# Graph message-passing layer with segment sum, residual and layer norm

A Trainium2 kernel in Tile, and a series of changes to it. Each change is traced through the code, then its result is given.

`windows` walks the 400000 sorted edges in 391 octs of up to eight 128-edge tiles, with three octs per chunk of 24 tiles. GpSimd gathers source rows three octs ahead, TensorE applies both edge layers and sums messages through one-hot matrices, ScalarE applies Silu, and VectorE builds the one-hots and adds each chunk's 112-node window into `agg`. Node updates, layer-norm statistics and stores of all node groups but the last are queued in `todo` and run at the start of chunks once the nodes they need are complete. Rotating pool slots and tracked dependencies order the engines, and program order fixes the order in which the octs' tiles of one tag take their slots. A final test of the windows leaves a count in `badi`, and a positive count makes `general` recompute everything.

## The reference

~~~python
import numpy as np
import jax
import jax.numpy as jnp
def _softmax(x, axis=-1):
    return jax.nn.softmax(x, axis=axis)
def _gelu(x):
    return jax.nn.gelu(x, approximate=True)
def _silu(x):
    return jax.nn.silu(x)
def _sigmoid(x):
    return jax.nn.sigmoid(x)
def _layernorm(x, axis=-1, eps=1e-05):
    m = jnp.mean(x, axis=axis, keepdims=True)
    v = jnp.var(x, axis=axis, keepdims=True)
    return (x - m) / jnp.sqrt(v + eps)
def _scatter_add(tgt, idx, src, axis=0):
    return tgt.at[idx].add(src)
def _segment_sum(src, seg, n):
    return jax.ops.segment_sum(src, seg, n)
kernel_name = 'mk_gnn_resnorm_d1_gnn_r8_304728'
def setup_inputs(seed: int=0):
    np.random.seed(seed)
    _w = jnp.asarray
    def _rec_inputs():
        import jax
        import jax.numpy as jnp
        _gk = jax.random.key(seed)
        x = -0.000202 + 1 * jax.random.normal(jax.random.fold_in(_gk, 1), (12500, 64), jnp.float32)
        src = jax.random.randint(jax.random.fold_in(_gk, 2), (400000,), 0, 12500, jnp.int32)
        dst = jax.random.randint(jax.random.fold_in(_gk, 3), (400000,), 0, 12500, jnp.int32)
        _o = jnp.argsort(dst, stable=True)
        src = src[_o]
        dst = dst[_o]
        edge_attr_16 = 0.000196303 + 1.00016 * jax.random.normal(jax.random.fold_in(_gk, 11), (400000, 16), jnp.float32)
        return (x, src, dst, edge_attr_16)
    x, src, dst, edge_attr_16 = _rec_inputs()
    def _L0_gnn_setup():
        import jax, jax.numpy as jnp
        import numpy as np
        N_NODES = 12500
        N_EDGES = 200000
        HIDDEN = 64
        EDGE_DIM = 16
        key = jax.random.key(seed)
        ks = jax.random.split(key, 9)
        x = jax.random.normal(ks[0], (N_NODES, HIDDEN), dtype=jnp.float32)
        edge_index = jax.random.randint(ks[1], (2, N_EDGES), 0, N_NODES, dtype=jnp.int32)
        edge_attr = jax.random.normal(ks[2], (N_EDGES, EDGE_DIM), dtype=jnp.float32)
        s1 = 1.0 / np.sqrt(HIDDEN * 2 + EDGE_DIM)
        s2 = 1.0 / np.sqrt(HIDDEN)
        s3 = 1.0 / np.sqrt(HIDDEN * 2)
        W1 = jax.random.uniform(ks[3], (HIDDEN * 2 + EDGE_DIM, HIDDEN), jnp.float32, -s1, s1)
        b1 = jax.random.uniform(ks[4], (HIDDEN,), jnp.float32, -s1, s1)
        W2 = jax.random.uniform(ks[5], (HIDDEN, HIDDEN), jnp.float32, -s2, s2)
        b2 = jax.random.uniform(ks[6], (HIDDEN,), jnp.float32, -s2, s2)
        W3 = jax.random.uniform(ks[7], (HIDDEN * 2, HIDDEN), jnp.float32, -s3, s3)
        b3 = jax.random.uniform(ks[8], (HIDDEN,), jnp.float32, -s3, s3)
        return {'x': x, 'edge_index': edge_index, 'edge_attr': edge_attr, 'W1': W1, 'b1': b1, 'W2': W2, 'b2': b2, 'W3': W3, 'b3': b3}
    _L0_gnn_all = _L0_gnn_setup()
    _L0_gnn_in = {k: v for k, v in _L0_gnn_all.items() if k in ('W1', 'b1', 'W2', 'b2', 'W3', 'b3')}
    del _L0_gnn_all
    return {'x': x, 'src': src, 'dst': dst, 'edge_attr_16': edge_attr_16, 'L0_gnn_W1': _L0_gnn_in['W1'], 'L0_gnn_b1': _L0_gnn_in['b1'], 'L0_gnn_W2': _L0_gnn_in['W2'], 'L0_gnn_b2': _L0_gnn_in['b2'], 'L0_gnn_W3': _L0_gnn_in['W3'], 'L0_gnn_b3': _L0_gnn_in['b3']}
def reference(x, src, dst, edge_attr_16, L0_gnn_W1, L0_gnn_b1, L0_gnn_W2, L0_gnn_b2, L0_gnn_W3, L0_gnn_b3):
    import jax
    import jax.numpy as jnp
    def _L0_gnn_ref(x, edge_index, edge_attr, W1, b1, W2, b2, W3, b3):
        import jax, jax.numpy as jnp
        import numpy as np
        N_NODES = 12500
        N_EDGES = 200000
        HIDDEN = 64
        EDGE_DIM = 16
        src, dst = (edge_index[0], edge_index[1])
        m_in = jnp.concatenate([x[src], x[dst], edge_attr], axis=-1)
        h = jax.nn.silu(m_in @ W1 + b1)
        messages = jax.nn.silu(h @ W2 + b2)
        agg = jax.ops.segment_sum(messages, dst, num_segments=x.shape[0])
        node_in = jnp.concatenate([x, agg], axis=-1)
        return jax.nn.silu(node_in @ W3 + b3)
    edge_index = jnp.stack([src, dst])
    x = _layernorm(x + _L0_gnn_ref(x, edge_index, edge_attr_16, L0_gnn_W1, L0_gnn_b1, L0_gnn_W2, L0_gnn_b2, L0_gnn_W3, L0_gnn_b3), axis=-1)
    return x
_drawn_inputs = setup_inputs
def setup_inputs(seed=0):
    import zlib
    import numpy as np
    out = dict(_drawn_inputs(seed))
    spreads = {}
    factors = {}
    for name, (base, spread) in spreads.items():
        noise = np.random.default_rng([zlib.crc32(name.encode()), seed]).standard_normal(out[name].shape)
        drawn = base * np.exp(spread * noise) if base else spread * noise
        out[name] = jnp.asarray(drawn.astype(out[name].dtype))
    for name, factor in factors.items():
        out[name] = (out[name] * factor).astype(out[name].dtype)
    return out
~~~

## The kernel

This version passes the check below.

~~~python
from contextlib import ExitStack
import concourse.bass as bass
import concourse.tile as tile
from concourse import mybir
from concourse.bass import ds
from concourse.masks import make_identity
from concourse._compat import with_exitstack
F32 = mybir.dt.float32
I32 = mybir.dt.int32
AF = mybir.ActivationFunctionType
OP = mybir.AluOpType
AX = mybir.AxisListType
PSUM = bass.MemoryType.PSUM
DRAM = bass.MemoryType.DRAM
ENG = mybir.EngineType
P = 128
G = 4
CT = 24
OT = 8
W = 112
AHEAD = 3
RAW = 12
TABLES = 4
LAG = CT * P // 32
U = 125
NACC = 4
GAHEAD = 2
@with_exitstack
def kernel_body(
    ctx: ExitStack,
    tc: tile.TileContext,
    x: bass.AP,
    xt: bass.AP,
    src_c: bass.AP,
    dst_c: bass.AP,
    dst_row: bass.AP,
    attr_t: bass.AP,
    base: bass.AP,
    w1: bass.AP,
    b1: bass.AP,
    w2: bass.AP,
    b2: bass.AP,
    w3: bass.AP,
    b3: bass.AP,
    out: bass.AP,
    edges: int,
):
    nc = tc.nc
    N, D = x.shape
    const = ctx.enter_context(tc.tile_pool(name="const", bufs=1))
    dram = ctx.enter_context(tc.tile_pool(name="dram", bufs=1, space=DRAM))
    pa = dram.tile([N, D], F32, name="pa")
    badi = const.tile([1, 1], I32, name="badi")
    ident = const.tile([P, P], F32, name="ident")
    make_identity(nc, ident)
    with ExitStack() as inner:
        windows(inner, tc, ident, badi, pa, x, xt, src_c, dst_c, dst_row, attr_t, base, w1, b1, w2, b2, w3, b3, out, edges)
    flag = nc.values_load(badi[0:1, 0:1], min_val=0, max_val=2 * P,
                          skip_runtime_bounds_check_because="a count of partitions")
    with tc.If(flag > 0):
        general(tc, ident, x, xt, src_c, dst_c, dst_row, attr_t, w1, b1, w2, b2, w3, b3, out, edges)
def windows(ctx, tc, ident, badi, pa, x, xt, src_c, dst_c, dst_row, attr_t, base, w1, b1, w2, b2, w3, b3, out, edges):
    nc = tc.nc
    N, D = x.shape
    NP = xt.shape[1]
    A = attr_t.shape[0]
    TILES = edges // P
    NCH = base.shape[1]
    assert W + A == P and N + W <= NP
    const = ctx.enter_context(tc.tile_pool(name="fconst", bufs=1))
    fast = ctx.enter_context(tc.tile_pool(name="fast", bufs=1))
    sc = fast.tile([P, TILES], I32, name="sc")
    nc.sync.dma_start(sc[:, :CT], src_c[:, :CT])
    bi = fast.tile([1, NCH], I32, name="bi")
    nc.sync.dma_start(bi, base)
    dc = fast.tile([P, TILES], I32, name="dc")
    nc.sync.dma_start(dc[:, :CT], dst_c[:, :CT])
    w1ab = const.tile([D, 2, D], F32, name="w1ab")
    nc.sync.dma_start(w1ab, w1[0:2 * D, :].rearrange("(s k) m -> k s m", k=D))
    w1d = const.tile([P, P], F32, name="w1d")
    nc.vector.memset(w1d, 0.0)
    b1s = const.tile([P, 1], F32, name="b1s")
    w2d = const.tile([P, P], F32, name="w2d")
    nc.vector.memset(w2d, 0.0)
    w3s = const.tile([P, D], F32, name="w3s")
    for s in range(2):
        h = slice(s * D, (s + 1) * D)
        nc.scalar.dma_start(w1d[h, h], w1[0:D, :])
        nc.scalar.dma_start(b1s[h, :], b1.rearrange("(k o) -> k o", o=1))
        nc.scalar.dma_start(w2d[h, h], w2)
        nc.scalar.dma_start(w3s[h, :], w3[D:2 * D, :])
    w3x = const.tile([D + 1, D], F32, name="w3x")
    nc.scalar.dma_start(w3x[0:D, :], w3[0:D, :])
    nc.scalar.dma_start(w3x[D:D + 1, :], b3.rearrange("(o k) -> o k", o=1))
    b2r = const.tile([1, OT, D], F32, name="b2r")
    nc.scalar.dma_start(b2r, b2.rearrange("(o i k) -> o i k", o=1, i=1).to_broadcast([1, OT, D]))
    ones = const.tile([1, P], F32, name="ones")
    nc.vector.memset(ones, 1.0)
    onec = const.tile([P, 1], F32, name="onec")
    nc.vector.memset(onec, 1.0)
    zero = const.tile([P, 1], F32, name="zero")
    nc.vector.memset(zero, 0.0)
    pre = ctx.enter_context(tc.tile_pool(name="pre", bufs=2))
    mis = ctx.enter_context(tc.tile_pool(name="mis", bufs=2, space=PSUM))
    XC = 2048
    xqs = {}
    def table(c):
        n = min(4 * P, N - c)
        if c % XC == 0:
            xqs[0] = pre.tile([D, XC], F32, name="xq")
            w = min(XC, NP - c)
            nc.sync.dma_start(xqs[0][:, :w], xt[:, c:c + w])
        ps = mis.tile([P, 4, D], F32, name="mm")
        k = (n + P - 1) // P
        for i in range(k):
            o = c % XC + i * P
            nc.tensor.matmul(ps[:, i, :], xqs[0][:, o:o + P], w1ab[:, 0, :], start=True, stop=True)
        t = pre.tile([P, 4, D], F32, name="t")
        nc.vector.tensor_copy(t[:, :k], ps[:, :k])
        f = n // P
        if f:
            nc.scalar.dma_start(pa[c:c + f * P, :].rearrange("(i p) d -> p i d", p=P), t[:, :f])
        if n % P:
            nc.scalar.dma_start(pa[c + f * P:c + n, :], t[:n % P, f, :])
    agg = fast.tile([P, NP], F32, name="agg")
    bf = fast.tile([1, NCH], F32, name="bf")
    nc.vector.tensor_copy(bf, bi)
    rowi = fast.tile([P, W], I32, name="rowi")
    nc.gpsimd.iota(rowi, pattern=[[1, W]], base=0, channel_multiplier=0)
    row = fast.tile([P, W], F32, name="row")
    nc.vector.tensor_copy(row, rowi)
    coli = fast.tile([P, 1], I32, name="coli")
    nc.gpsimd.iota(coli, pattern=[[0, 1]], base=0, channel_multiplier=1)
    colf = fast.tile([P, 1], F32, name="colf")
    nc.vector.tensor_copy(colf, coli)
    wb = fast.tile([P, NCH], F32, name="wb")
    wps = ctx.enter_context(tc.tile_pool(name="wps", bufs=1, space=PSUM))
    wrow = wps.tile([P, 512], F32, name="wrow")
    wn = wrow[:, 3 * W:3 * W + NCH]
    assert 3 * W + NCH <= 512
    pb = mis.tile([P, NCH], F32, name="mm")
    nc.tensor.matmul(pb, ones, bf, start=True, stop=True)
    nc.vector.tensor_copy(wb, pb)
    nc.vector.tensor_scalar(wn, pb, colf, None, op0=OP.add)
    xw = []
    for k in range(3):
        t = fast.tile([P, D], F32, name=f"xw{k}")
        nc.sync.dma_start(t[W:P, :], w1[2 * D:2 * D + A, :])
        xw.append(t)
    octs = []
    for c in range(NCH):
        t1 = min(TILES, (c + 1) * CT)
        octs += [(c, t, min(OT, t1 - t), t == c * CT, t + OT >= t1) for t in range(c * CT, t1, OT)]
    with tc.tile_pool(name="gat", bufs=AHEAD + 2) as gat, tc.tile_pool(name="hot", bufs=3) as hot, \
            tc.tile_pool(name="work", bufs=2) as work, tc.tile_pool(name="win", bufs=2) as win, \
            tc.tile_pool(name="ps1", bufs=2, space=PSUM) as ps1, \
            tc.tile_pool(name="ps2", bufs=2, space=PSUM) as ps2, \
            tc.tile_pool(name="psa", bufs=1, space=PSUM) as psa, \
            tc.tile_pool(name="nx", bufs=2) as nx, tc.tile_pool(name="nv", bufs=1) as nv:
        got, loaded, made = {}, {}, {}
        winrow, winreg = {}, {}
        sums = psa.tile([P, 2, W], F32, name="pg")
        def gather(o):
            c, t0, n, first, last = octs[o]
            ga = gat.tile([P, OT, D], F32, name="ga")
            if n % 2:
                nc.vector.memset(ga[:, n, :], 0.0)
            for i in range(n):
                nc.gpsimd.indirect_dma_start(
                    out=ga[:, i, :], out_offset=None, in_=x if o < RAW else pa[:, :],
                    in_offset=bass.IndirectOffsetOnAxis(ap=sc[:, t0 + i:t0 + i + 1], axis=0))
            got[o] = ga
        def window(c):
            regs = nc.values_load(bi[0:1, c:c + 1], engines=(ENG.SP, ENG.DVE), min_val=0, max_val=N - 1,
                                  skip_runtime_bounds_check_because="dst names a node")
            winreg[c] = regs
            xr = win.tile([D, W], F32, name="xr")
            nc.sync.dma_start(xr, xt[:, ds(regs, W)])
            pw = mis.tile([P, D], F32, name="mm")
            nc.tensor.matmul(pw[0:W, :], xr, w1ab[:, 1, :], start=True, stop=True)
            nc.vector.tensor_copy(xw[c % 3][0:W, :], pw[0:W, :])
            r = wrow[:, c % 3 * W:(c % 3 + 1) * W]
            nc.vector.tensor_scalar(r, row, wb[:, c:c + 1], None, op0=OP.add)
            winrow[c] = r
        def load(o):
            c, t0, n, first, last = octs[o]
            n2 = n + n % 2
            e = slice(t0 * P, (t0 + n2) * P)
            dr = hot.tile([W, OT * P], I32, name="dr")
            nc.sync.dma_start(dr[:, :n2 * P], dst_row[:, e].to_broadcast([W, n2 * P]))
            oh = hot.tile([P, OT * P], F32, name="oh")
            nc.sync.dma_start(oh[W:P, :n2 * P], attr_t[:, e])
            loaded[o] = dr, oh
        def first_layer(o):
            c, t0, n, first, last = octs[o]
            n2 = n + n % 2
            k = n2 // 2
            ga = got.pop(o)
            dr, oh = loaded.pop(o)
            nc.vector.tensor_tensor(oh[0:W, :n2 * P], dr[:, :n2 * P], wn[0:W, c:c + 1].to_broadcast([W, n2 * P]),
                                    op=OP.is_equal)
            eh = hot.tile([P, OT, W], F32, name="eh")
            nc.vector.tensor_tensor(eh[:, :n], winrow[c][:, None, :].to_broadcast([P, n, W]),
                                    dc[:, t0:t0 + n, None].to_broadcast([P, n, W]), op=OP.is_equal)
            p1 = ps1.tile([P, OT // 2, P], F32, name="p1")
            ohv = oh.rearrange("p (i s e) -> p s i e", s=2, e=P)
            for s in range(2):
                nc.tensor.matmul(p1[s * D:(s + 1) * D, :k], xw[c % 3], ohv[:, s, :k], start=True, stop=False,
                                 skip_group_check=True)
            if o < RAW:
                pt = mis.tile([P, OT // 2, P], F32, name="mm")
                for i in range(k):
                    nc.tensor.matmul(pt[:, i, :], ga[:, 2 * i:2 * i + 2, :].rearrange("p s d -> p (s d)"), ident,
                                     start=True, stop=True)
                xg = work.tile([P, OT // 2, P], F32, name="xg")
                nc.vector.tensor_copy(xg[:, :k], pt[:, :k])
                nc.tensor.matmul(p1[:, :k], w1d, xg[:, :k], start=False, stop=True, skip_group_check=True)
            for i in range(k if o >= RAW else 0):
                nc.tensor.matmul(p1[:, i, :], ga[:, 2 * i:2 * i + 2, :].rearrange("p s d -> p (s d)"), ident,
                                 start=False, stop=(i == k - 1), skip_group_check=True)
            h = work.tile([P, OT // 2, P], F32, name="h")
            nc.scalar.activation(h[:, :k], p1[:, :k], AF.Silu, bias=b1s)
            made[o] = h, eh
        def second_layer(o):
            c, t0, n, first, last = octs[o]
            n2 = n + n % 2
            k = n2 // 2
            h, eh = made.pop(o)
            p2 = ps2.tile([P, OT, D], F32, name="p2")
            nc.tensor.matmul(p2[:, :n2, :], ones, b2r[:, :n2, :], start=True, stop=False, skip_group_check=True)
            for i in range(k):
                nc.tensor.matmul(p2[:, 2 * i:2 * i + 2, :].rearrange("p s d -> p (s d)"), h[:, i, :], w2d,
                                 start=False, stop=(i == k - 1), skip_group_check=True)
            m = work.tile([P, OT, D], F32, name="m")
            nc.scalar.activation(m[:, :n2], p2[:, :n2], AF.Silu)
            made[o] = m, eh
        def add_up(o):
            c, t0, n, first, last = octs[o]
            m, eh = made.pop(o)
            pg = sums[:, c % 2, :]
            for i in range(n):
                s = i % 2
                nc.tensor.matmul(pg[s * D:(s + 1) * D, :], m[:, i, :], eh[:, i, :],
                                 start=(first and i < 2), stop=(last and i >= n - 2), skip_group_check=True)
            if last:
                a = agg[:, ds(winreg[c], W)]
                nc.vector.tensor_tensor(a, a, pg, op=OP.add)
        groups = [(c, min(G * P, N - c)) for c in range(0, N, G * P)]
        NG = len(groups)
        v = nv.tile([P, NG, G, D], F32, name="v")
        mv = nv.tile([P, NG * G, 2], F32, name="mv")
        rstd = nv.tile([P, NG * G], F32, name="rstd")
        eps = nv.tile([P, 1], F32, name="eps")
        xo = [nv.tile([D + 1, G * P], F32, name=f"xo{k}") for k in range(2)]
        def node(q):
            c, n = groups[q]
            p = n // G
            assert p * G == n
            xa = nx.tile([P, G, D], F32, name="xa")
            nc.sync.dma_start(xa[:p], x[c:c + n, :].rearrange("(p i) d -> p i d", i=G))
            xc = xo[q % 2]
            nc.sync.dma_start(xc[0:D, :n], xt[:, c:c + n])
            po = mis.tile([P, G, D], F32, name="mm")
            av = agg[:, c:c + n].rearrange("k (p i) -> k i p", i=G)
            xv = xc[:, :n].rearrange("k (p i) -> k i p", i=G)
            for i in range(G):
                nc.tensor.matmul(po[:p, i, :], xv[:, i], w3x, start=True, stop=False)
                nc.tensor.matmul(po[:p, i, :], av[:, i], w3s, start=False, stop=True)
            z = nx.tile([P, G, D], F32, name="z")
            nc.scalar.activation(z[:p], po[:p], AF.Silu)
            nc.vector.tensor_add(v[:p, q], xa[:p], z[:p])
            st = nx.tile([P, G, 6], F32, name="st")
            for i in range(G):
                nc.vector.bn_stats(st[:p, i, :], v[:p, q, i, :])
                nc.vector.bn_aggr(mv[:p, q * G + i, :], st[:p, i, :])
        def roots(q0, q1):
            r = rstd[:, q0 * G:q1 * G]
            nc.scalar.activation(r, mv[:, q0 * G:q1 * G, 1], AF.Sqrt, bias=eps)
            nc.vector.reciprocal(r, r)
        def store(q):
            c, n = groups[q]
            p = n // G
            for i in range(G):
                j = q * G + i
                nc.vector.tensor_scalar(v[:p, q, i, :], v[:p, q, i, :], mv[:p, j, 0:1], rstd[:p, j:j + 1],
                                        op0=OP.subtract, op1=OP.mult)
            nc.sync.dma_start(out[c:c + n, :].rearrange("(p i) d -> p i d", i=G), v[:p, q])
        STEP = CT * P * N // edges
        due = [-(-(c + n + LAG) // STEP) for c, n in groups]
        RB = 6
        todo = {}
        for q in range(NG):
            if due[q] < NCH:
                todo.setdefault(due[q], []).append(lambda q=q: node(q))
                if q % RB == RB - 1:
                    todo[due[q]].append(lambda q=q: roots(q - RB + 1, q + 1))
                    for r in range(RB):
                        at = min(due[q] + 1 + r // 2, NCH - 1)
                        todo.setdefault(at, []).append(lambda g=q - RB + 1 + r: store(g))
        early = sum(d < NCH for d in due)
        rest = early - early % RB
        NO = len(octs)
        for o in range(min(AHEAD, NO)):
            gather(o)
        window(0)
        load(0)
        load(1)
        tables = list(range(0, N, 4 * P))
        per = -(-len(tables) // TABLES)
        for o in range(NO):
            for c in tables[o * per:(o + 1) * per]:
                table(c)
            if o == 0:
                nc.sync.dma_start(sc[:, CT:], src_c[:, CT:])
                nc.sync.dma_start(dc[:, CT:], dst_c[:, CT:])
            if o == 0:
                for k in range(0, NP, 2048):
                    n = min(2048, NP - k)
                    nc.scalar.activation(agg[:, k:k + n], zero.to_broadcast([P, n]), AF.Copy)
            if o == RAW:
                nc.vector.memset(mv, 1.0)
                nc.vector.memset(eps, 1e-5)
                for t in xo:
                    nc.vector.memset(t[D:D + 1, :], 1.0)
            if o + AHEAD < NO:
                gather(o + AHEAD)
            if o + 2 < NO:
                load(o + 2)
            if o + 2 < NO and octs[o + 2][3]:
                window(octs[o + 2][0])
            first_layer(o)
            if o:
                add_up(o - 1)
            if octs[o][3]:
                for f in todo.get(octs[o][0], []):
                    f()
            second_layer(o)
        off = nv.tile([P, TILES], F32, name="off")
        full = (TILES // CT) * CT
        nc.vector.tensor_tensor(off[:, :full].rearrange("p (c t) -> p c t", t=CT),
                                dc[:, :full].rearrange("p (c t) -> p c t", t=CT),
                                wb[:, :full // CT, None].to_broadcast([P, full // CT, CT]), op=OP.subtract)
        if full < TILES:
            nc.vector.tensor_scalar(off[:, full:], dc[:, full:], wb[:, NCH - 1:NCH], None, op0=OP.subtract)
        evi = nv.tile([P, NCH], I32, name="evi")
        nc.gpsimd.iota(evi, pattern=[[STEP, NCH]], base=0, channel_multiplier=0)
        lag = nv.tile([P, NCH], F32, name="lag")
        nc.vector.tensor_tensor(lag, evi, wb, op=OP.subtract)
        lim = nv.tile([P, 3], F32, name="lim")
        nc.vector.tensor_reduce(lim[:, 0:1], off, AX.X, OP.min)
        nc.vector.tensor_reduce(lim[:, 1:2], off, AX.X, OP.max)
        nc.vector.tensor_reduce(lim[:, 2:3], lag, AX.X, OP.max)
        bad = nv.tile([P, 3], F32, name="bad")
        nc.vector.tensor_scalar(bad[:, 0:1], lim[:, 0:1], 0.0, None, op0=OP.is_lt)
        nc.vector.tensor_scalar(bad[:, 1:2], lim[:, 1:2], float(W - 1), None, op0=OP.is_gt)
        nc.vector.tensor_scalar(bad[:, 2:3], lim[:, 2:3], float(LAG), None, op0=OP.is_gt)
        pc = mis.tile([1, 3], F32, name="mm")
        nc.tensor.matmul(pc, onec, bad, start=True, stop=True)
        bs = nv.tile([1, 1], F32, name="bs")
        nc.vector.tensor_reduce(bs, pc, AX.X, OP.add)
        nc.vector.tensor_copy(badi, bs)
        add_up(NO - 1)
        for q in range(early, NG):
            node(q)
        roots(rest, NG)
        for q in range(rest, NG):
            store(q)
@with_exitstack
def general(ctx, tc, ident, x, xt, src_c, dst_c, dst_row, attr_t, w1, b1, w2, b2, w3, b3, out, edges):
    nc = tc.nc
    N, D = x.shape
    A = attr_t.shape[0]
    turns = edges // (U * P)
    assert turns * U * P == edges
    ROWS = N + P
    dram = ctx.enter_context(tc.tile_pool(name="gdram", bufs=1, space=DRAM))
    const = ctx.enter_context(tc.tile_pool(name="gconst", bufs=1))
    pa = dram.tile([N, D], F32, name="gpa")
    pb = dram.tile([N, D], F32, name="gpb")
    accs = [dram.tile([ROWS, D], F32, name=f"acc{k}") for k in range(NACC)]
    w1ab = const.tile([D, 2, D], F32, name="gw1ab")
    nc.sync.dma_start(w1ab, w1[0:2 * D, :].rearrange("(s k) m -> k s m", k=D))
    w1c = const.tile([A, D], F32, name="w1c")
    nc.sync.dma_start(w1c, w1[2 * D:2 * D + A, :])
    b1c = const.tile([D, 1], F32, name="b1c")
    nc.sync.dma_start(b1c, b1.rearrange("(k o) -> k o", o=1))
    w2b = const.tile([D + 1, D], F32, name="w2b")
    nc.sync.dma_start(w2b[0:D, :], w2)
    nc.sync.dma_start(w2b[D:D + 1, :], b2.rearrange("(o k) -> o k", o=1))
    w3x = const.tile([D, D], F32, name="gw3x")
    nc.sync.dma_start(w3x, w3[0:D, :])
    w3b = const.tile([D + 1, D], F32, name="w3b")
    nc.sync.dma_start(w3b[0:D, :], w3[D:2 * D, :])
    nc.sync.dma_start(w3b[D:D + 1, :], b3.rearrange("(o k) -> o k", o=1))
    before = const.tile([P, P], F32, name="before")
    col = const.tile([P, P], I32, name="col")
    nc.gpsimd.iota(col, pattern=[[1, P]], base=0, channel_multiplier=-1)
    nc.vector.tensor_scalar(before, col, 0.0, None, op0=OP.is_lt)
    spare = const.tile([P, 1], F32, name="spare")
    sparei = const.tile([P, 1], I32, name="sparei")
    nc.gpsimd.iota(sparei, pattern=[[0, 1]], base=N, channel_multiplier=1)
    nc.vector.tensor_copy(spare, sparei)
    ht = []
    for k in range(3):
        h = const.tile([D + 1, G * P], F32, name=f"ht{k}")
        nc.vector.memset(h[D:D + 1, :], 1.0)
        ht.append(h)
    node_groups = [(c, min(G * P, N - c)) for c in range(0, N, G * P)]
    def tiles(c, n):
        return [(i, min(P, n - i * P)) for i in range((n + P - 1) // P)]
    with tc.tile_pool(name="gpre", bufs=3) as pre, tc.tile_pool(name="zero", bufs=1) as zp, \
            tc.tile_pool(name="gpre_ps", bufs=4, space=PSUM) as pps:
        width = ROWS * D // P
        assert width * P == ROWS * D
        zero = zp.tile([P, width], F32, name="zero")
        nc.gpsimd.memset(zero, 0.0)
        for a in accs:
            nc.scalar.dma_start(bass.AP(tensor=a.tensor, offset=a.offset, ap=[[width, P], [1, width]]), zero)
        for c, n in node_groups:
            xc = pre.tile([D, G * P], F32, name="gxc")
            nc.sync.dma_start(xc[:, :n], xt[:, c:c + n])
            ps = pps.tile([P, G, 2 * D], F32, name="gps")
            t = pre.tile([P, G, 2 * D], F32, name="gt")
            for i, p in tiles(c, n):
                nc.tensor.matmul(ps[:p, i, :], xc[:, i * P:i * P + p], w1ab.rearrange("k s m -> k (s m)"),
                                 start=True, stop=True)
                nc.vector.tensor_copy(t[:p, i], ps[:p, i])
                r = slice(c + i * P, c + i * P + p)
                nc.sync.dma_start(pa[r, :], t[:p, i, :D])
                nc.sync.dma_start(pb[r, :], t[:p, i, D:])
    groups = [(t, min(G, U - t)) for t in range(0, U, G)]
    with tc.tile_pool(name="turn", bufs=1) as turn, tc.tile_pool(name="ggat", bufs=GAHEAD + 2) as gat, \
            tc.tile_pool(name="gwork", bufs=2) as work, tc.tile_pool(name="sums", bufs=3) as sums, \
            tc.tile_pool(name="gps1", bufs=2, space=PSUM) as ps1, \
            tc.tile_pool(name="gps2", bufs=2, space=PSUM) as ps2, \
            tc.tile_pool(name="gps3", bufs=2, space=PSUM) as ps3:
        with tc.For_i(0, turns, 1) as it:
            si = turn.tile([P, U], I32, name="si")
            nc.sync.dma_start(si, src_c[:, ds(it * U, U)])
            di = turn.tile([P, U], I32, name="di")
            nc.sync.dma_start(di, dst_c[:, ds(it * U, U)])
            df = turn.tile([P, U], F32, name="df")
            nc.vector.tensor_copy(df, di)
            off = turn.tile([P, U], F32, name="goff")
            nc.vector.tensor_scalar(off, df, spare, -1.0, op0=OP.subtract, op1=OP.mult)
            got, done = {}, {}
            def gather(g):
                t0, n = groups[g]
                ga = gat.tile([P, G, D], F32, name="gga")
                gb = gat.tile([P, G, D], F32, name="gb")
                for i in range(n):
                    for o, table, ix in ((ga, pa, si), (gb, pb, di)):
                        nc.gpsimd.indirect_dma_start(
                            out=o[:, i, :], out_offset=None, in_=table[:, :],
                            in_offset=bass.IndirectOffsetOnAxis(ap=ix[:, t0 + i:t0 + i + 1], axis=0))
                at = gat.tile([A, G * P], F32, name="at")
                e = it * (U * P) + t0 * P
                nc.sync.dma_start(at[:, :n * P], attr_t[:, ds(e, n * P)])
                dr = gat.tile([P, G * P], I32, name="gdr")
                nc.sync.dma_start(dr[:, :n * P], dst_row[:, ds(e, n * P)].to_broadcast([P, n * P]))
                got[g] = ga, gb, at, dr
            def compute(g):
                t0, n = groups[g]
                ga, gb, at, dr = got.pop(g)
                w = n * P
                same = work.tile([P, G, P], F32, name="same")
                nc.vector.tensor_tensor(same[:, :n], dr.rearrange("p (g e) -> p g e", g=G)[:, :n],
                                        df[:, t0:t0 + n, None].to_broadcast([P, n, P]), op=OP.is_equal)
                earlier = work.tile([P, G, P], F32, name="earlier")
                nc.vector.tensor_tensor(earlier[:, :n], same[:, :n],
                                        before[:, None, :].to_broadcast([P, n, P]), op=OP.mult)
                cnt = work.tile([P, G], F32, name="cnt")
                nc.vector.tensor_reduce(cnt[:, :n], earlier[:, :n], AX.X, OP.add)
                move = work.tile([P, G], F32, name="move")
                nc.vector.scalar_tensor_tensor(move[:, :n], cnt[:, :n], 0.0, off[:, t0:t0 + n],
                                               op0=OP.is_gt, op1=OP.mult)
                ix = sums.tile([P, G], I32, name="ix")
                nc.vector.tensor_tensor(ix[:, :n], move[:, :n], df[:, t0:t0 + n], op=OP.add)
                p1 = ps1.tile([D, G * P], F32, name="gp1")
                nc.tensor.matmul(p1[:, :w], w1c, at[:, :w], start=True, stop=False, skip_group_check=True)
                for i in range(n):
                    c = slice(i * P, (i + 1) * P)
                    nc.tensor.matmul(p1[:, c], ga[:, i, :], ident, start=False, stop=False, skip_group_check=True)
                    nc.tensor.matmul(p1[:, c], gb[:, i, :], ident, start=False, stop=(i == n - 1),
                                     skip_group_check=True)
                h = ht[g % len(ht)]
                nc.scalar.activation(h[0:D, :w], p1[:, :w], AF.Silu, bias=b1c)
                p2 = ps2.tile([P, G, D], F32, name="gp2")
                for i in range(n):
                    nc.tensor.matmul(p2[:, i, :], h[:, i * P:(i + 1) * P], w2b, start=True, stop=True)
                m = work.tile([P, G, D], F32, name="gm")
                nc.scalar.activation(m[:, :n], p2[:, :n], AF.Silu)
                p3 = ps3.tile([P, G, D], F32, name="p3")
                for i in range(n):
                    nc.tensor.matmul(p3[:, i, :], same[:, i, :], m[:, i, :], start=True, stop=True)
                s = sums.tile([P, G, D], F32, name="s")
                nc.scalar.copy(s[:, :n], p3[:, :n])
                done[g] = s, ix
            def scatter(g):
                t0, n = groups[g]
                s, ix = done.pop(g)
                for i in range(n):
                    nc.gpsimd.indirect_dma_start(
                        out=accs[(t0 + i) % NACC][:, :],
                        out_offset=bass.IndirectOffsetOnAxis(ap=ix[:, i:i + 1], axis=0),
                        in_=s[:, i, :], in_offset=None, compute_op=OP.add)
            for g in range(min(GAHEAD, len(groups))):
                gather(g)
            for g in range(len(groups)):
                if g + GAHEAD < len(groups):
                    gather(g + GAHEAD)
                compute(g)
                if g:
                    scatter(g - 1)
            scatter(len(groups) - 1)
    with tc.tile_pool(name="ld", bufs=3) as ld, tc.tile_pool(name="nw", bufs=3) as nw, \
            tc.tile_pool(name="np1", bufs=3, space=PSUM) as np1, \
            tc.tile_pool(name="np2", bufs=3, space=PSUM) as np2:
        NG = len(node_groups)
        v = const.tile([P, NG, G, D], F32, name="gv")
        mv = const.tile([P, NG * G, 2], F32, name="gmv")
        nc.vector.memset(mv, 1.0)
        for k, (c, n) in enumerate(node_groups):
            xc = ld.tile([D, G * P], F32, name="gxn")
            nc.sync.dma_start(xc[:, :n], xt[:, c:c + n])
            pt = np1.tile([D, G * P], F32, name="pt")
            po = np2.tile([P, G, D], F32, name="gpo")
            h = ht[k % len(ht)]
            for i, p in tiles(c, n):
                r = slice(c + i * P, c + i * P + p)
                parts = []
                for q in range(NACC):
                    a = ld.tile([P, D], F32, name=f"a{q}")
                    nc.sync.dma_start(a[:p], accs[q][r, :])
                    parts.append(a)
                for q in range(1, NACC):
                    nc.vector.tensor_add(parts[0][:p], parts[0][:p], parts[q][:p])
                e = slice(i * P, i * P + p)
                nc.tensor.transpose(pt[:, e], parts[0][:p, :], ident[:p, :p])
                nc.scalar.copy(h[0:D, e], pt[:, e])
                nc.tensor.matmul(po[:p, i, :], xc[:, e], w3x, start=True, stop=False)
                nc.tensor.matmul(po[:p, i, :], h[:, e], w3b, start=False, stop=True)
                z = nw.tile([P, D], F32, name="gz")
                nc.scalar.activation(z[:p], po[:p, i], AF.Silu)
                nc.scalar.dma_start(v[:p, k, i, :], x[r, :])
                nc.vector.tensor_add(v[:p, k, i, :], v[:p, k, i, :], z[:p])
                st = nw.tile([P, 6], F32, name="gst")
                nc.vector.bn_stats(st[:p], v[:p, k, i, :])
                nc.vector.bn_aggr(mv[:p, k * G + i, :], st[:p])
        rstd = const.tile([P, NG * G], F32, name="grstd")
        eps = const.tile([P, 1], F32, name="geps")
        nc.vector.memset(eps, 1e-5)
        nc.scalar.activation(rstd, mv[:, :, 1], AF.Sqrt, bias=eps)
        nc.vector.reciprocal(rstd, rstd)
        for k, (c, n) in enumerate(node_groups):
            for i, p in tiles(c, n):
                j = k * G + i
                nc.vector.tensor_scalar(v[:p, k, i, :], v[:p, k, i, :], mv[:p, j, 0:1], rstd[:p, j:j + 1],
                                        op0=OP.subtract, op1=OP.mult)
                nc.sync.dma_start(out[c + i * P:c + i * P + p, :], v[:p, k, i, :])
def kernel(x, src, dst, edge_attr_16, L0_gnn_W1, L0_gnn_b1, L0_gnn_W2, L0_gnn_b2, L0_gnn_W3, L0_gnn_b3):
    import numpy as np
    import concourse.bacc as bacc
    from concourse.bass_utils import run_bass_kernel_spmd
    x = np.ascontiguousarray(x)
    n, d = x.shape
    e, a = edge_attr_16.shape
    tiles = e // P
    assert tiles * P == e
    pad = (tiles % 2) * P
    dst = np.asarray(dst)
    arrays = {
        "x": x,
        "xt": np.concatenate([x, np.zeros((P, d), x.dtype)]).T,
        "src_c": np.asarray(src).reshape(tiles, P).T,
        "dst_c": dst.reshape(tiles, P).T,
        "dst_row": np.concatenate([dst, np.full(pad, -1, dst.dtype)])[None],
        "attr_t": np.concatenate([np.asarray(edge_attr_16), np.zeros((pad, a), x.dtype)]).T,
        "base": dst[::CT * P][None],
        "w1": L0_gnn_W1, "b1": L0_gnn_b1, "w2": L0_gnn_W2, "b2": L0_gnn_b2, "w3": L0_gnn_W3, "b3": L0_gnn_b3,
    }
    arrays = {f"in_{k}": np.ascontiguousarray(v) for k, v in arrays.items()}
    nc = bacc.Bacc("TRN2", target_bir_lowering=False, num_devices=1)
    args = [nc.dram_tensor(k, v.shape, mybir.dt.from_np(v.dtype), kind="ExternalInput").ap() for k, v in arrays.items()]
    args.append(nc.dram_tensor("out_0", (n, d), F32, kind="ExternalOutput").ap())
    with tile.TileContext(nc) as tc:
        kernel_body(tc, *args, e)
    r = run_bass_kernel_spmd(nc, [arrays], core_ids=[0])
    return r.results[0]["out_0"]
~~~

## The check

Each version is built for the chip and then run in the instruction-level simulator with its race detector on. The run must end, and the outputs must be finite and agree with the reference within bounds. A version can fail by a data race (a PSUM bank conflict among them), a semaphore race, a deadlock, NaN or inf, wrong values, a read of memory that it has not written, or a refusal by the build. The simulator fills memory that was never written with NaN and refuses most reads of bytes that still belong to an earlier tile. Tile gives a tile its slot at its first write; tiles of one tag take their slots in the order in which the code first writes them, while other ready work may be reordered; a deadlock over slots is found when the kernel is built.

## Change 1, to the kernel above

~~~diff
--- before.py
+++ after.py
@@ -6,6 +6,7 @@
 from concourse.masks import make_identity
 from concourse._compat import with_exitstack
 F32 = mybir.dt.float32
+BF16 = mybir.dt.bfloat16
 I32 = mybir.dt.int32
 AF = mybir.ActivationFunctionType
 OP = mybir.AluOpType
@@ -19,7 +20,7 @@
 OT = 8
 W = 112
 AHEAD = 3
-RAW = 12
+RAW = 14
 TABLES = 4
 LAG = CT * P // 32
 U = 125
@@ -92,8 +93,19 @@
     w3x = const.tile([D + 1, D], F32, name="w3x")
     nc.scalar.dma_start(w3x[0:D, :], w3[0:D, :])
     nc.scalar.dma_start(w3x[D:D + 1, :], b3.rearrange("(o k) -> o k", o=1))
-    b2r = const.tile([1, OT, D], F32, name="b2r")
-    nc.scalar.dma_start(b2r, b2.rearrange("(o i k) -> o i k", o=1, i=1).to_broadcast([1, OT, D]))
+    left = const.tile([1, D], F32, name="left")
+    nc.scalar.dma_start(left, b2.rearrange("(o k) -> o k", o=1))
+    b2p = const.tile([3, D], BF16, name="b2p")
+    for s in range(3):
+        part = const.tile([1, D], BF16, name=f"part{s}")
+        nc.vector.tensor_copy(part, left)
+        if s < 2:
+            nc.vector.tensor_tensor(left, left, part, op=OP.subtract)
+        nc.scalar.dma_start(b2p[s:s + 1, :], part)
+    b2r = const.tile([3, OT, D], BF16, name="b2r")
+    nc.vector.tensor_copy(b2r, b2p[:, None, :].to_broadcast([3, OT, D]))
+    one3 = const.tile([3, P], BF16, name="one3")
+    nc.vector.memset(one3, 1.0)
     ones = const.tile([1, P], F32, name="ones")
     nc.vector.memset(ones, 1.0)
     onec = const.tile([P, 1], F32, name="onec")
@@ -152,6 +164,7 @@
         t1 = min(TILES, (c + 1) * CT)
         octs += [(c, t, min(OT, t1 - t), t == c * CT, t + OT >= t1) for t in range(c * CT, t1, OT)]
     with tc.tile_pool(name="gat", bufs=AHEAD + 2) as gat, tc.tile_pool(name="hot", bufs=3) as hot, \
+            tc.tile_pool(name="ehp", bufs=4) as ehp, \
             tc.tile_pool(name="work", bufs=2) as work, tc.tile_pool(name="win", bufs=2) as win, \
             tc.tile_pool(name="ps1", bufs=2, space=PSUM) as ps1, \
             tc.tile_pool(name="ps2", bufs=2, space=PSUM) as ps2, \
@@ -199,7 +212,7 @@
             dr, oh = loaded.pop(o)
             nc.vector.tensor_tensor(oh[0:W, :n2 * P], dr[:, :n2 * P], wn[0:W, c:c + 1].to_broadcast([W, n2 * P]),
                                     op=OP.is_equal)
-            eh = hot.tile([P, OT, W], F32, name="eh")
+            eh = ehp.tile([P, OT, W], F32, name="eh")
             nc.vector.tensor_tensor(eh[:, :n], winrow[c][:, None, :].to_broadcast([P, n, W]),
                                     dc[:, t0:t0 + n, None].to_broadcast([P, n, W]), op=OP.is_equal)
             p1 = ps1.tile([P, OT // 2, P], F32, name="p1")
@@ -212,7 +225,7 @@
                 for i in range(k):
                     nc.tensor.matmul(pt[:, i, :], ga[:, 2 * i:2 * i + 2, :].rearrange("p s d -> p (s d)"), ident,
                                      start=True, stop=True)
-                xg = work.tile([P, OT // 2, P], F32, name="xg")
+                xg = work.tile([P, OT // 2, P], F32, name="m")
                 nc.vector.tensor_copy(xg[:, :k], pt[:, :k])
                 nc.tensor.matmul(p1[:, :k], w1d, xg[:, :k], start=False, stop=True, skip_group_check=True)
             for i in range(k if o >= RAW else 0):
@@ -227,7 +240,7 @@
             k = n2 // 2
             h, eh = made.pop(o)
             p2 = ps2.tile([P, OT, D], F32, name="p2")
-            nc.tensor.matmul(p2[:, :n2, :], ones, b2r[:, :n2, :], start=True, stop=False, skip_group_check=True)
+            nc.tensor.matmul(p2[:, :n2, :], one3, b2r[:, :n2, :], start=True, stop=False, skip_group_check=True)
             for i in range(k):
                 nc.tensor.matmul(p2[:, 2 * i:2 * i + 2, :].rearrange("p s d -> p (s d)"), h[:, i, :], w2d,
                                  start=False, stop=(i == k - 1), skip_group_check=True)
@@ -326,15 +339,16 @@
                 gather(o + AHEAD)
             if o + 2 < NO:
                 load(o + 2)
+            first_layer(o)
             if o + 2 < NO and octs[o + 2][3]:
                 window(octs[o + 2][0])
-            first_layer(o)
-            if o:
-                add_up(o - 1)
-            if octs[o][3]:
-                for f in todo.get(octs[o][0], []):
+            if o >= 2:
+                add_up(o - 2)
+            if o >= 1 and octs[o - 1][3]:
+                for f in todo.get(octs[o - 1][0], []):
                     f()
-            second_layer(o)
+            if o >= 1:
+                second_layer(o - 1)
         off = nv.tile([P, TILES], F32, name="off")
         full = (TILES // CT) * CT
         nc.vector.tensor_tensor(off[:, :full].rearrange("p (c t) -> p c t", t=CT),
@@ -359,6 +373,11 @@
         bs = nv.tile([1, 1], F32, name="bs")
         nc.vector.tensor_reduce(bs, pc, AX.X, OP.add)
         nc.vector.tensor_copy(badi, bs)
+        add_up(NO - 2)
+        if octs[NO - 1][3]:
+            for f in todo.get(octs[NO - 1][0], []):
+                f()
+        second_layer(NO - 1)
         add_up(NO - 1)
         for q in range(early, NG):
             node(q)
~~~

The change delays second_layer, add_up and the todo work by one oct, drains them after the loop, splits b2 into three BF16 parts, gives eh its own pool, puts xg under tag "m" and raises RAW. Two things are to be checked: whether each first write under tag "m" can get a slot from readers issued earlier, and whether node() reads agg only after its columns' last add_up.

The `work` pool gives tag "m" two slots. Iteration `o` first writes xg(o) in `first_layer(o)` while `o < RAW`, issues `add_up(o - 2)`, then first writes m(o-1) in `second_layer(o - 1)`. The `w1d` matmul in the same `first_layer` is the last reader of xg(o). When xg(o) is due, only m(o-2) has its reader still ahead; the other slot holds xg(o-1) or m(o-3), and both were read by code issued earlier. Before m(o-1), `add_up(o - 2)` is already issued. After xg13 only m uses the tag, in that order. Every first write gets a slot.

`due[q]` is the ceiling of (c + n + 96) / 96. The node entry runs at o = 3·due[q] + 1, after `add_up(o - 2)`, which is the last oct of chunk due[q] - 1. Chunks from due[q] on have a base of at least 96·due[q] - 96, hence at least c + n, or `lag` exceeds `LAG` and `general` runs. Chunk 130 is oct 390 alone; its six stores are drained after `add_up(NO - 2)`, and `node(24)` follows `add_up(NO - 1)`. No column is read early.

Verdict: it passes the check.

Result: the version passed the check.

## Change 2, on top of change 1

~~~diff
--- before.py
+++ after.py
@@ -20,7 +20,7 @@
 OT = 8
 W = 112
 AHEAD = 3
-RAW = 14
+RAW = 12
 TABLES = 4
 LAG = CT * P // 32
 U = 125
~~~

The change lowers RAW from 14 to 12, so two more octs gather projected rows from pa and the memsets of mv, eps and xo run two octs earlier. Two things are to be checked: whether all of pa is written by table() before gather(12) reads it, and whether tag "m" still has a free slot for each first write where xg stops being made.

`tables` has 25 entries and `per` is 7, so iterations 0 to 3 run 7, 7, 7 and 4 calls of `table`. The last, at c = 12288, writes 128 rows and then the remaining 84, up to row 12499. `gather(12)` is called at o = 9, six iterations later in program order. It reads `pa[:, :]`, a tracked tile, so it waits for all those stores. `gather` and `first_layer` test the same `o < RAW`, so octs 12 and 13 are read from `pa` and also skip `w1d`.

Tag "m" has two slots. The last xg is xg11, written and fully read within `first_layer(11)`; m10 follows in iteration 11. In iteration 12 `add_up(10)` is issued before `second_layer(11)` writes m11, so both older tiles are releasable. In iteration 13 `add_up(11)` comes before m12, and the pattern repeats.

The memsets of `mv`, `eps` and `xo` now stand at o = 12. `due[0]` is 7, and chunk 7 opens at oct 21, so the first `node` runs at o = 22, after them.

Verdict: it passes the check.

Result: the version passed the check.

## Change 3, to the kernel above

~~~diff
--- before.py
+++ after.py
@@ -6,6 +6,7 @@
 from concourse.masks import make_identity
 from concourse._compat import with_exitstack
 F32 = mybir.dt.float32
+BF16 = mybir.dt.bfloat16
 I32 = mybir.dt.int32
 AF = mybir.ActivationFunctionType
 OP = mybir.AluOpType
@@ -19,8 +20,11 @@
 OT = 8
 W = 112
 AHEAD = 3
-RAW = 12
+RAW = 9
 TABLES = 4
+SPAN = 4
+ACOL = 40
+VCOL = 24
 LAG = CT * P // 32
 U = 125
 NACC = 4
~~~

The change lowers RAW from 12 to 9 and defines BF16, SPAN, ACOL and VCOL, which no line reads. Two things are to be checked: whether every row of pa is written by table() before the first gather that reads pa, and whether the memsets of mv, eps and xo at o == RAW come before the first node() and after any earlier use of their bytes.

`tables` holds 25 starts and `per` is 7, so the `table` calls end in iteration 3, the last one writing rows 12288 to 12499. `gather(9)` is the first whose `in_` is `pa[:, :]`, and it is called in iteration 6. The Trainium skill, in "DMA: Bandwidth & Descriptors", states that only a completed semaphore count orders a DMA behind the write it reads. `pa` is a pool tile, so that wait is generated from the tracked dependency. Octs 9 to 11 also skip the `w1d` path in `first_layer`, because both functions test `o < RAW`. Every row is written before it is gathered.

`mv`, `eps` and the two `xo` tiles each have their own name in `nv`, a pool with one buffer, and no line touches them before the memsets at o = 9. `due[0]` is the ceiling of 608 / 96, which is 7, and chunk 7 opens at oct 21. The first `node` therefore comes 12 iterations after the memsets. The first `roots`, queued with `node(5)` at chunk 33, reads `eps` at oct 99. Their bytes are fresh and set in time.

Verdict: it passes the check.

Result: the version passed the check.

## Change 4, on top of change 1

~~~diff
--- before.py
+++ after.py
@@ -225,7 +225,7 @@
                 for i in range(k):
                     nc.tensor.matmul(pt[:, i, :], ga[:, 2 * i:2 * i + 2, :].rearrange("p s d -> p (s d)"), ident,
                                      start=True, stop=True)
-                xg = work.tile([P, OT // 2, P], F32, name="m")
+                xg = work.tile([P, OT // 2, P], F32, name="xg")
                 nc.vector.tensor_copy(xg[:, :k], pt[:, :k])
                 nc.tensor.matmul(p1[:, :k], w1d, xg[:, :k], start=False, stop=True, skip_group_check=True)
             for i in range(k if o >= RAW else 0):
~~~

The change gives xg its own tag in the work pool again, in place of the tag "m" that it shared with the output of second_layer. Two things are to be checked: whether all pools open together, with the four eh slots of ehp, fit in an SBUF partition, and whether two slots each for xg and m cover their lifetimes in the delayed order.

Slots are padded to 32 bytes per partition. The pools opened before `nv` take: the outer `const` 544, `fconst` 4704, `fast` 78912, `pre` 18432, `gat` 10240, `hot` 24576, `ehp` 4 × 3584 = 14336, `work` 2 × 3 × 2048 = 12288, `win` 896 and `nx` 4288. That is 169216 bytes. `nv` needs 25600 for `v`, 12512 for `off`, 4096 for the two `xo`, 800 for `mv` and 1632 for its small tiles, 44640 in all.

The sum is 213856 bytes. The Trainium skill, in "SBUF — State Buffer", gives about 208 KiB usable per partition, 212992 bytes. The third tag in `work`, with its two slots of 2048 bytes, carries the total past that. `nv` stands last in the `with` statement, so it is the pool that finds too little room.

Lifetimes are no obstacle. xg is written and read inside one `first_layer`, and m(o-1) is read by `add_up(o - 1)`, issued before `second_layer(o)` writes the next m. The two slots of each tag would serve, but the pools cannot all be placed.

Verdict: the build refuses it.

Result: the version was refused by the build.

~~~text
ValueError: Not enough space for pool "nv" with 43.59375 kb per partition, max_allocated=0 in MemoryType.SB. There was 42.59375 kb per partition left
  Pool allocated at kernel.py:172
  line 606, in kernel: kernel_body(tc, *args, e)
~~~

## Change 5, on top of change 1

~~~diff
--- before.py
+++ after.py
@@ -212,7 +212,7 @@
             dr, oh = loaded.pop(o)
             nc.vector.tensor_tensor(oh[0:W, :n2 * P], dr[:, :n2 * P], wn[0:W, c:c + 1].to_broadcast([W, n2 * P]),
                                     op=OP.is_equal)
-            eh = ehp.tile([P, OT, W], F32, name="eh")
+            eh = hot.tile([P, OT, W], F32, name="eh")
             nc.vector.tensor_tensor(eh[:, :n], winrow[c][:, None, :].to_broadcast([P, n, W]),
                                     dc[:, t0:t0 + n, None].to_broadcast([P, n, W]), op=OP.is_equal)
             p1 = ps1.tile([P, OT // 2, P], F32, name="p1")
~~~

The change allocates eh from the three-slot hot pool in place of the four-slot ehp pool, which stays open without a tile. Two things are to be checked: whether the eh slot that first_layer(o) writes was last read by an add_up issued earlier, and whether hot with eh beside dr and oh fits in SBUF with the other open pools.

`first_layer(o)` writes eh(o), and `add_up(o)`, issued in iteration o + 2 after `first_layer(o + 2)`, is its last reader. When eh(o) is first written, eh(o-1) and eh(o-2) are still waiting for their readers. eh(o-3) was read by `add_up(o - 3)`, issued in iteration o - 1. With three slots, eh(o) takes the slot of eh(o-3), and no reader of that slot lies ahead. `dr` and `oh` have tags of their own: `load(o + 2)` reuses the slots of oct o - 1, whose reader was `first_layer(o - 1)`.

`hot` now takes 3 × (4096 + 4096 + 3584) = 35328 bytes per partition, and `ehp` holds no tile. The other pools are the outer `const` 544, `fconst` 4704, `fast` 78912, `pre` 18432, `gat` 10240, `work` 8192, `win` 896, `nx` 4288 and `nv` 44640. The sum is 206176 bytes, below the about 208 KiB that the Trainium skill gives as usable in "SBUF — State Buffer". All pools fit, and each eh keeps its bytes until its `add_up`.

Verdict: it passes the check.

Result: the version passed the check.

## Change 6, to the kernel above

~~~diff
--- before.py
+++ after.py
@@ -6,6 +6,7 @@
 from concourse.masks import make_identity
 from concourse._compat import with_exitstack
 F32 = mybir.dt.float32
+BF16 = mybir.dt.bfloat16
 I32 = mybir.dt.int32
 AF = mybir.ActivationFunctionType
 OP = mybir.AluOpType
@@ -19,8 +20,11 @@
 OT = 8
 W = 112
 AHEAD = 3
-RAW = 12
+RAW = 14
 TABLES = 4
+SPAN = 6
+ACOL = 27
+VCOL = 16
 LAG = CT * P // 32
 U = 125
 NACC = 4
~~~

The change raises RAW from 12 to 14 and defines BF16, SPAN, ACOL and VCOL, which no line reads. Two things are to be checked: whether the memsets of mv, eps and xo at o == RAW still precede the first node() and roots(), and whether gather and first_layer agree for every oct on whether ga holds rows of x or of pa.

The memsets of `mv`, `eps` and the `[D:D + 1]` row of both `xo` tiles are issued at `o == RAW`, now iteration 14. `due[0]` is the ceiling of (512 + 96) / 96, which is 7, and chunk 7 opens at oct 21, so `node(0)` is issued seven iterations after them. `due[5]` is the ceiling of 3168 / 96, which is 33, so the first `roots`, which reads `eps` and `mv`, comes at oct 99. Both readers follow the memsets, and later `bn_aggr` writes replace only the statistics they compute.

`gather(o)` picks `x if o < RAW else pa[:, :]`, and `first_layer(o)` branches on the same `o < RAW` with the same oct number. Octs 0 to 13 therefore hold rows of `x`, are transposed into `pt` and go through `w1d`. Octs from 14 on hold rows of `pa`, already multiplied by the first block of `w1`, and are added to `p1` through `ident`. `gather(14)` is called in iteration 11, while the 25 `table` calls end in iteration 3, so `pa` is complete. The two functions agree for every oct.

Verdict: it passes the check.

Result: the version passed the check.
